# A change to a kernel

A Trainium2 kernel in Tile for eight cores. Each change is traced through the code before it is run; then its result is given, and at the end why.

## The inputs

From the reference program:

~~~python
kernel_name = 'mk_prb_d2_jaxref_r4_d173a2'
~~~

The reference program's inputs, by name, type and shape, before any split over the cores:

~~~text
L0_attn_x: bfloat16 [8, 512, 256]
L0_attn_Wqkv: bfloat16 [16, 256, 48]
L0_attn_bqkv: bfloat16 [16, 48]
L0_attn_Wout: bfloat16 [256, 256]
L0_attn_bout: bfloat16 [256]
L0_ffn_gate_w: bfloat16 [8, 256]
L0_ffn_gate_b: bfloat16 [8]
L0_ffn_w1: bfloat16 [8, 256, 352]
L0_ffn_b1: bfloat16 [8, 352]
L0_ffn_w3: bfloat16 [8, 256, 352]
L0_ffn_b3: bfloat16 [8, 352]
L0_ffn_w2: bfloat16 [8, 352, 256]
L0_ffn_b2: bfloat16 [8, 256]
L0_ffn_sw1: bfloat16 [256, 352]
L0_ffn_sb1: bfloat16 [352]
L0_ffn_sw3: bfloat16 [256, 352]
L0_ffn_sb3: bfloat16 [352]
L0_ffn_sw2: bfloat16 [352, 256]
L0_ffn_sb2: bfloat16 [256]
L1_attn_Wz: bfloat16 [4, 256, 64]
L1_attn_bz: bfloat16 [4, 64]
L1_attn_Wh: bfloat16 [4, 256, 64]
L1_attn_bh: bfloat16 [4, 64]
L1_attn_Wg: bfloat16 [256, 256]
L1_attn_bg: bfloat16 [256]
L1_ffn_gate: bfloat16 [8, 256]
L1_ffn_corr_bias: bfloat16 [8]
L1_ffn_w1: bfloat16 [8, 128, 128]
L1_ffn_w2: bfloat16 [8, 128, 128]
L1_ffn_fc1_w: bfloat16 [128, 256]
L1_ffn_fc2_w: bfloat16 [256, 128]
L1_ffn_up_w: bfloat16 [1024, 256]
L1_ffn_down_w: bfloat16 [256, 1024]
~~~

## The kernel

This version passes the check below.

~~~python
import concourse.bass as bass
import concourse.tile as tile
from concourse import mybir
from concourse.masks import make_identity
BF = mybir.dt.bfloat16
F16 = mybir.dt.float16
F32 = mybir.dt.float32
ACT = mybir.ActivationFunctionType
ALU = mybir.AluOpType
AX = mybir.AxisListType
H0 = 352
NCH = 25
def input_shard_spec():
    return {"L0_attn_x": (("core_a", "core_b", "hbm"), None, None)}
def kernel(tc: tile.TileContext, ins: dict, outs: list) -> None:
    nc = tc.nc
    out = outs[0]
    ins = {k: v[:] for k, v in ins.items()}
    nosync = mybir.DependencyInfo(mybir.DependencyClass.NoSync, mybir.DependencyReason.DATA)
    def bc(ap, shape):
        return ap.to_broadcast(shape)
    with (
        tc.sbuf_pool(name="const", bufs=1) as cp,
        tc.sbuf_pool(name="work", bufs=1) as wp,
        tc.psum_pool(name="psS", bufs=4) as psS,
        tc.psum_pool(name="psU", bufs=2) as psU,
        tc.psum_pool(name="psV", bufs=2) as psV,
        tc.sbuf_pool(name="l0", bufs=1) as p0,
    ):
        attcm = tc.sbuf_pool(name="att", bufs=1)
        pa = attcm.__enter__()
        cur = [pa]
        def ptS(shape, dt=F32):
            return psS.tile(shape, dt, tag="S", name="S")
        def ptX(shape, dt=F32):
            return psU.tile(shape, dt, tag="U", name="U")
        def ptV(shape, dt=F32):
            return psV.tile(shape, dt, tag="V", name="V")
        xs = cp.tile([128, 4, 256], BF, name="xs")
        xsrc = ins["L0_attn_x"].rearrange("o (t p) d -> p (o t) d", p=128)
        for t in range(0, 4, 2):
            nc.sync.dma_start(out=xs[:, t:t + 2, :], in_=xsrc[:, t:t + 2, :])
        def flat(n, c=128):
            a = ins[n].flatten() if len(ins[n].shape) > 1 else ins[n]
            return a.rearrange("(r c) -> r c", c=c)
        prowA = cp.tile([40, 128], BF, name="prowA")
        bq = ins["L0_attn_bqkv"].rearrange("(g i) e -> g i e", i=4)
        prow3 = prowA.rearrange("p (i e) -> p i e", i=4)
        q2 = nc.scalar
        q2.dma_start(out=prow3[0:4], in_=bq[:, :, 0:32])
        q2.dma_start(out=prow3[4:8], in_=bq[:, :, 16:48])
        q2.dma_start(out=prowA[8:24, :], in_=flat("L0_ffn_gate_w"))
        q2.dma_start(out=prowA[24:40, :], in_=flat("L1_ffn_gate"))
        wqkv = pa.tile([128, 2, 16, 48], BF, name="wqkv")
        for k in range(2):
            nc.sync.dma_start(
                out=wqkv[:, k],
                in_=ins["L0_attn_Wqkv"][:, k * 128:(k + 1) * 128, :].rearrange("h p e -> p h e"),
            )
        bvrow = cp.tile([1, 16, 16], BF, name="bvrow")
        nc.sync.dma_start(out=bvrow[:], in_=ins["L0_attn_bqkv"][:, 32:48].rearrange("(o h) e -> o h e", o=1))
        prow = cp.tile([64, 128], BF, name="prow")
        nc.vector.memset(prow[:], 0.0)
        q2 = nc.sync
        for nm, r0 in (("1", 0), ("3", 25)):
            q2.dma_start(out=prow[r0:r0 + 22, :], in_=flat("L0_ffn_b" + nm))
            q2.dma_start(out=prow[r0 + 22:r0 + 24, :], in_=ins["L0_ffn_sb" + nm][0:256].rearrange("(r c) -> r c", c=128))
            q2.dma_start(out=prow[r0 + 24:r0 + 25, 0:96], in_=ins["L0_ffn_sb" + nm][256:352].rearrange("(r c) -> r c", c=96))
        gb0 = cp.tile([128, 8], BF, name="gb0")
        q2.dma_start(out=gb0[:], in_=ins["L0_ffn_gate_b"].partition_broadcast(128))
        w1s = p0.tile([128, 2, 9 * H0], BF, name="w1s")
        w3s = p0.tile([128, 2, 9 * H0], BF, name="w3s")
        w2s = p0.tile([128, NCH, 256], BF, name="w2s")
        for (dst, nm) in ((w3s, "L0_ffn_sw3"), (w1s, "L0_ffn_sw1")):
            nc.sync.dma_start(out=dst[:, :, 8 * H0:9 * H0], in_=ins[nm].rearrange("(k p) h -> p k h", p=128))
        def load_up(e0, n=2):
            for (dst, nm) in ((w3s, "L0_ffn_w3"), (w1s, "L0_ffn_w1")):
                for k in range(2):
                    nc.sync.dma_start(
                        out=dst[:, k, e0 * H0:(e0 + n) * H0].rearrange("p (e h) -> p e h", e=n),
                        in_=ins[nm][e0:e0 + n, k * 128:(k + 1) * 128, :].rearrange("e p h -> p e h"),
                    )
        load_up(0)
        l1w2 = pa.tile([128, 8, 128], BF, name="l1w2")
        nc.sync.dma_start(out=l1w2[:], in_=ins["L1_ffn_w2"].rearrange("e p c -> p e c"))
        for e0 in (2, 4, 6):
            load_up(e0)
        upT = cp.tile([128, 2, 1024], BF, name="upT")
        dnT = cp.tile([128, 8, 256], BF, name="dnT")
        w1T = cp.tile([128, 8, 128], BF, name="w1T")
        fcT = cp.tile([128, 4, 128], BF, name="fcT")
        wouts = p0.tile([128, 2, 256], BF, name="wouts")
        nc.sync.dma_start(out=wouts[:], in_=ins["L0_attn_Wout"].rearrange("(k p) d -> p k d", p=128))
        nc.sync.dma_start(out=w2s[:, 22:24, :], in_=ins["L0_ffn_sw2"][0:256, :].rearrange("(c p) d -> p c d", p=128))
        nc.sync.dma_start(out=w2s[0:96, 24, :], in_=ins["L0_ffn_sw2"][256:352, :])
        w2f = ins["L0_ffn_w2"].rearrange("e h d -> (e h) d").rearrange("(c p) d -> p c d", p=128)
        nc.sync.dma_start(out=w2s[:, 0:11, :], in_=w2f[:, 0:11, :])
        nc.sync.dma_start(out=w2s[:, 11:22, :], in_=w2f[:, 11:22, :])
        nc.sync.dma_start_transpose(out=upT[:], in_=ins["L1_ffn_up_w"])
        nc.sync.dma_start_transpose(out=dnT[:], in_=ins["L1_ffn_down_w"])
        nc.sync.dma_start_transpose(out=w1T[:].rearrange("p e c -> p (e c)"), in_=ins["L1_ffn_w1"].rearrange("e p c -> (e p) c"))
        nc.sync.dma_start_transpose(out=fcT[:, 0:2, :], in_=ins["L1_ffn_fc1_w"])
        nc.sync.dma_start_transpose(out=fcT[:, 2:4, :].rearrange("p a b -> p (a b)"), in_=ins["L1_ffn_fc2_w"])
        b2c = cp.tile([10, 256], BF, name="b2c")
        q2.dma_start(out=b2c[0:8, :], in_=ins["L0_ffn_b2"][:, :])
        q2.dma_start(out=b2c[8:9, :], in_=ins["L0_ffn_sb2"].rearrange("(r c) -> r c", r=1))
        q2.dma_start(out=b2c[9:10, :], in_=ins["L0_attn_bout"].rearrange("(r c) -> r c", r=1))
        prow1 = cp.tile([6, 128], BF, name="prow1")
        q2.dma_start(out=prow1[0:2, :], in_=flat("L1_attn_bz"))
        q2.dma_start(out=prow1[2:4, :], in_=flat("L1_attn_bh"))
        q2.dma_start(out=prow1[4:6, :], in_=flat("L1_attn_bg"))
        gb1 = cp.tile([128, 8], BF, name="gb1")
        q2.dma_start(out=gb1[:], in_=ins["L1_ffn_corr_bias"].partition_broadcast(128))
        wz = cp.tile([128, 2, 4, 64], BF, name="wz")
        wh = cp.tile([128, 2, 4, 64], BF, name="wh")
        for k in range(2):
            nc.sync.dma_start(out=wz[:, k], in_=ins["L1_attn_Wz"][:, k * 128:(k + 1) * 128, :].rearrange("n p c -> p n c"))
            nc.sync.dma_start(out=wh[:, k], in_=ins["L1_attn_Wh"][:, k * 128:(k + 1) * 128, :].rearrange("n p c -> p n c"))
        wg = cp.tile([128, 2, 256], BF, name="wg")
        nc.sync.dma_start(out=wg[:], in_=ins["L1_attn_Wg"].rearrange("(k p) d -> p k d", p=128))
        half = cp.tile([128, 4], F32, name="half")
        nc.gpsimd.memset(half[:], -0.5)
        idf = cp.tile([128, 128], F32, name="idf")
        make_identity(nc, idf[:])
        idh = cp.tile([128, 128], F16, name="idh")
        nc.gpsimd.tensor_copy(idh[:], idf[:])
        idb = cp.tile([128, 128], BF, name="idb")
        nc.gpsimd.tensor_copy(idb[:], idf[:])
        iot = cp.tile([128, 8], F32, name="iot")
        nc.gpsimd.iota(iot[:], pattern=[[-1, 8]], base=8, channel_multiplier=0, allow_small_or_imprecise_dtypes=True)
        onesr = cp.tile([1, 128], BF, name="onesr")
        nc.gpsimd.memset(onesr[:], 1.0)
        vaug = pa.tile([128, 4, 16, 17], BF, name="vaug")
        nc.gpsimd.memset(vaug[:, :, :, 16:17], 1.0)
        rwT = cp.tile([10, 512], F16, name="rwT")
        nc.gpsimd.memset(rwT[:], 1.0)
        sel = cp.tile([8, 8, 128], F16, name="sel")
        nc.gpsimd.memset(sel[:], 1.0)
        nc.gpsimd.affine_select(out=sel[:], in_=sel[:], pattern=[[-1, 8], [0, 128]], compare_op=ALU.is_equal, fill=0.0, base=0, channel_multiplier=1)
        def small(nm, shape, dt=F32):
            return wp.tile(list(shape), dt, name=nm)
        def layernorm_T(src, t0, nt, xnT, lo, pfx):
            st = small(pfx + "st", (128, nt, 6))
            mv = small(pfx + "mv", (128, nt, 2))
            ve = small(pfx + "ve", (128, nt))
            rs = small(pfx + "rs", (128, nt))
            xh = cur[0].tile([128, nt, 256], F16, name=pfx + "xh")
            xl = cur[0].tile([128, nt, 256], F16, name=pfx + "xl")
            for t in range(nt):
                nc.vector.bn_stats(st[:, t, :], src[:, t, :])
                nc.vector.bn_aggr(mv[:, t, :], st[:, t, :])
            nc.vector.tensor_scalar(out=ve[:], in0=mv[:, :, 1], scalar1=1e-5, scalar2=None, op0=ALU.add)
            nc.gpsimd.tensor_tensor(out=rs[:], in0=ve[:], in1=half[:, 0:nt], op=ALU.pow)
            for t in range(nt):
                nc.vector.tensor_scalar(out=xh[:, t, :], in0=src[:, t, :], scalar1=mv[:, t, 0:1], scalar2=rs[:, t:t + 1], op0=ALU.subtract, op1=ALU.mult)
            for u in range(0, nt, 2):
                pt = ptS([128, 2, 256], F16)
                for t in range(2):
                    for k in range(2):
                        nc.tensor.transpose(pt[:, k, t * 128:(t + 1) * 128], xh[:, u + t, k * 128:(k + 1) * 128], idh[:])
                s = slice((t0 + u) * 128, (t0 + u + 2) * 128)
                nc.scalar.activation(xnT[:, 0, s], pt[:, 0, :], ACT.Copy)
                nc.vector.tensor_copy(xnT[:, 1, s], pt[:, 1, :])
            for u in range(0, nt, 2):
                xf = cur[0].tile([128, 2, 256], F32, name=pfx + "xf", bufs=2)
                for t in range(2):
                    nc.vector.tensor_scalar(out=xf[:, t, :], in0=src[:, u + t, :], scalar1=mv[:, u + t, 0:1], scalar2=rs[:, u + t:u + t + 1], op0=ALU.subtract, op1=ALU.mult)
                nc.gpsimd.tensor_tensor(out=xl[:, u:u + 2, :], in0=xf[:], in1=xh[:, u:u + 2, :], op=ALU.subtract)
            s = slice(t0 * 128, (t0 + nt) * 128)
            pt = ptX([128, 2, nt * 128], F16)
            for t in range(nt):
                for k in range(2):
                    nc.tensor.transpose(pt[:, k, t * 128:(t + 1) * 128], xl[:, t, k * 128:(k + 1) * 128], idh[:])
            nc.vector.tensor_copy(lo[:, :, s], pt[:])
        def router_logits(xnT, lo, t0, nt, gT):
            lp = ptX([128, nt, 8])
            for t in range(nt):
                n = 0
                for src in (xnT, lo):
                    for k in range(2):
                        nc.tensor.matmul(lp[:, t, :], lhsT=src[:, k, (t0 + t) * 128:(t0 + t + 1) * 128], rhs=gT[:, k::2], start=(n == 0), stop=(n == 3))
                        n += 1
            return lp
        def top2(v, nt, pfx):
            sh = [128, nt, 8]
            cur = v
            ohs = []
            for i in range(2):
                m = small(f"{pfx}m{i}", (128, nt))
                nc.vector.tensor_reduce(out=m[:], in_=cur[:], axis=AX.X, op=ALU.max)
                eq = small(f"{pfx}eq{i}", sh)
                nc.vector.tensor_tensor(out=eq[:], in0=cur[:], in1=bc(m[:].unsqueeze(2), sh), op=ALU.is_equal)
                tt = small(f"{pfx}t{i}", sh)
                nc.vector.tensor_tensor(out=tt[:], in0=eq[:], in1=bc(iot[:].unsqueeze(1), sh), op=ALU.mult)
                mm = small(f"{pfx}mm{i}", (128, nt))
                nc.vector.tensor_reduce(out=mm[:], in_=tt[:], axis=AX.X, op=ALU.max)
                oh = small(f"{pfx}oh{i}", sh)
                nc.vector.tensor_tensor(out=oh[:], in0=tt[:], in1=bc(mm[:].unsqueeze(2), sh), op=ALU.is_equal)
                ohs.append(oh)
                if i == 0:
                    v2 = small(f"{pfx}v2", sh)
                    nc.vector.scalar_tensor_tensor(out=v2[:], in0=oh[:], scalar=-1e30, in1=cur[:], op0=ALU.mult, op1=ALU.add)
                    cur = v2
            msk = small(f"{pfx}msk", sh)
            nc.vector.tensor_tensor(out=msk[:], in0=ohs[0][:], in1=ohs[1][:], op=ALU.add)
            return msk
        def weights_T(w, dst, nt):
            tp = ptX([8, nt * 128], F16)
            for t in range(nt):
                nc.tensor.transpose(tp[:, t * 128:(t + 1) * 128], w[:, t, :], idh[:])
            nc.vector.tensor_copy(dst, tp[:])
        wu = ptX([128, 512])
        for i in range(14):
            nc.tensor.matmul(wu[:, 0:128], lhsT=idb[:], rhs=idb[:], start=True, stop=True)
        xnT = cp.tile([128, 2, 512], F16, name="xnT")
        xlo = pa.tile([128, 2, 512], F16, name="xlo")
        layernorm_T(xs, 0, 4, xnT, xlo, "a")
        pp = ptX([128, 40], BF)
        nc.tensor.transpose(pp[:], prowA[:], idb[0:40, 0:40])
        pcA = cp.tile([128, 8], F32, name="pcA")
        nc.scalar.activation(pcA[:], pp[:, 0:8], ACT.Copy)
        gTs = cp.tile([128, 32], BF, name="gTs")
        nc.scalar.activation(gTs[:], pp[:, 8:40], ACT.Copy)
        wqk = pa.tile([128, 2, 2, 16, 32], BF, name="wqk")
        for k in range(2):
            nc.vector.tensor_copy(wqk[:, k, 0], wqkv[:, k, :, 0:32])
            nc.vector.tensor_copy(wqk[:, k, 1], wqkv[:, k, :, 16:48])
        qT = pa.tile([128, 4, 512], BF, name="qT")
        kT = pa.tile([128, 4, 512], BF, name="kT")
        for g in range(4):
            qk = [ptS([128, 512]), ptS([128, 512])]
            for j in range(2):
                for k in range(2):
                    nc.tensor.matmul(qk[j][:], lhsT=wqk[:, k, j, 4 * g:4 * g + 4, :], rhs=xnT[:, k, :], start=(k == 0), stop=(k == 1))
            nc.vector.tensor_scalar(out=qT[:, g, :], in0=qk[0][:], scalar1=pcA[:, g:g + 1], scalar2=None, op0=ALU.add)
            nc.scalar.activation(kT[:, g, :], qk[1][:], ACT.Identity, bias=pcA[:, 4 + g:5 + g])
        for tp in range(2):
            vp = ptX([128, 2, 256])
            for t2 in range(2):
                t = tp * 2 + t2
                for k in range(2):
                    nc.tensor.matmul(vp[:, t2, :], lhsT=xnT[:, k, t * 128:(t + 1) * 128], rhs=wqkv[:, k, :, 32:48], start=(k == 0), stop=False)
                nc.tensor.matmul(vp[:, t2, :], lhsT=onesr[:], rhs=bvrow[:], start=False, stop=True)
            nc.vector.tensor_copy(vaug[:, 2 * tp:2 * tp + 2, :, 0:16], vp[:].rearrange("p t (h e) -> p t h e", e=16))
        y = cp.tile([128, 4, 256], BF, name="y")
        exps = []
        ls = cp.tile([128, 4, 4, 4], F32, name="ls")
        def sc_mm(S, off, g, i, j):
            w = 512 - 128 * j
            nc.tensor.matmul(
                S[:, off:off + w],
                lhsT=kT[32 * i:32 * i + 16, g, 128 * j:128 * (j + 1)],
                rhs=qT[32 * i:32 * i + 16, g, 128 * j:512],
                start=True, stop=True, tile_position=(32 * i, 0),
            )
        def do_exp(S, nm, step):
            P = pa.tile([128, 512], BF, tag="pt", name=nm, bufs=22)
            exps.append(nc.scalar.activation(P[:], S[:], ACT.Exp, scale=0.25))
            v = P[:].rearrange("p (q c) -> p q c", c=128)[:, 0::step, :]
            nc.gpsimd.affine_select(out=v, in_=v, pattern=[[0, -(-4 // step)], [1, 128]], compare_op=ALU.is_ge, fill=0.0, base=0, channel_multiplier=-1)
            return P
        pp = ptX([128, 64], BF)
        nc.tensor.transpose(pp[:], prow[:], idb[0:64, 0:64])
        pc = cp.tile([128, 64], F32, name="pc")
        nc.vector.tensor_copy(pc[:], pp[:])
        silus = []
        order = [22, 23, 24] + list(range(22))
        slot = {}
        pairs = [[22, 23], [24]] + [[c, c + 1] for c in range(0, 22, 2)]
        for pi, grp in enumerate(pairs):
            for b, c in enumerate(grp):
                slot[c] = (pi, b)
        g_all = p0.tile([128, NCH, 512], F16, name="g_all")
        def csize(c):
            return 96 if c == 24 else 128
        uts = {}
        def up_chunk(c, early):
            pi, b = slot[c]
            if pi not in uts:
                uts[pi] = p0.tile([128, 2, 512], F32, name="ut", bufs=6)
            ut = uts[pi]
            M = csize(c)
            h3 = wp.tile([128, 512], F32, name="h3", bufs=2)
            pt = ptX if early else ptS
            hb, ha = pt([128, 512]), pt([128, 512])
            for (h, ws) in ((hb, w3s), (ha, w1s)):
                for k in range(2):
                    nc.tensor.matmul(h[:M], lhsT=ws[:, k, 128 * c:128 * c + M], rhs=xnT[:, k, :], start=(k == 0), stop=(k == 1))
            if early:
                nc.vector.tensor_scalar(out=h3[:M, :], in0=hb[:M], scalar1=pc[:M, 25 + c:26 + c], scalar2=None, op0=ALU.add)
            else:
                nc.scalar.activation(h3[:M, :], hb[:M], ACT.Identity, bias=pc[:M, 25 + c:26 + c])
            nc.vector.scalar_tensor_tensor(out=ut[:M, b, :], in0=ha[:M], scalar=pc[:M, c:c + 1], in1=h3[:M, :], op0=ALU.add, op1=ALU.mult)
        def silu_pair(pi):
            ut = uts[pi]
            grp = pairs[pi]
            M = csize(grp[0])
            n = len(grp)
            if grp[0] >= 22:
                si = nc.scalar.activation(g_all[:M, grp[0]:grp[0] + n, :], ut[:M, 0:n, :], ACT.Silu)
            else:
                si = nc.scalar.activation(ut[:M, 0:n, :], ut[:M, 0:n, :], ACT.Silu)
                for b, c in enumerate(grp):
                    eng = nc.gpsimd if b == 1 else nc.vector
                    eng.tensor_tensor(out=g_all[:, c, :], in0=ut[:, b, :], in1=rwb[:, chunk_rw[c], :], op=ALU.mult)
            silus.append(si)
            tc.add_manual_dep(si.ins, exps[-1].ins.name, nosync, reason="act tables")
        def route():
            sh4 = [128, 4, 8]
            lp = router_logits(xnT, xlo, 0, 4, gTs[:, 0:16])
            rm = small("rm", (128, 4))
            nc.vector.tensor_reduce(out=rm[:], in_=lp[:], axis=AX.X, op=ALU.max)
            rl = small("rl", sh4)
            nc.vector.tensor_tensor(out=rl[:], in0=lp[:], in1=bc(rm[:].unsqueeze(2), sh4), op=ALU.subtract)
            re = small("re", sh4)
            exps.append(nc.scalar.activation(re[:], rl[:], ACT.Exp))
            rsum = small("rsum", (128, 4))
            nc.vector.tensor_reduce(out=rsum[:], in_=re[:], axis=AX.X, op=ALU.add)
            nc.vector.reciprocal(rsum[:], rsum[:])
            sc = small("sc", sh4)
            nc.vector.tensor_tensor(out=sc[:], in0=re[:], in1=bc(rsum[:].unsqueeze(2), sh4), op=ALU.mult)
            bs = small("bs", sh4)
            nc.vector.tensor_tensor(out=bs[:], in0=sc[:], in1=bc(gb0[:].unsqueeze(1), sh4), op=ALU.add)
            msk = top2(bs, 4, "r0")
            rw0 = small("rw0", sh4, dt=F16)
            nc.vector.tensor_tensor(out=rw0[:], in0=sc[:], in1=msk[:], op=ALU.mult)
            weights_T(rw0, rwT[0:8, :], 4)
            rwd = nc.dram_tensor("rw_scratch", [8, 512], F16)
            nc.sync.dma_start(out=rwd[:, :], in_=rwT[0:8, :])
            rwb = p0.tile([128, 14, 512], F16, name="rwb")
            nc.sync.dma_start(out=rwb[:, 0:8, :], in_=rwd[:, :].partition_broadcast(128))
            chunk_rw = {}
            nmix = 8
            for c in range(22):
                ea, eb = (128 * c) // H0, (128 * c + 127) // H0
                if ea == eb:
                    chunk_rw[c] = ea
                else:
                    pb = eb * H0 - 128 * c
                    nc.sync.dma_start(out=rwb[0:pb, nmix, :], in_=rwd[ea, :].partition_broadcast(pb))
                    nc.sync.dma_start(out=rwb[pb:128, nmix, :], in_=rwd[eb, :].partition_broadcast(128 - pb))
                    chunk_rw[c] = nmix
                    nmix += 1
            return rwb, chunk_rw
        EARLY = {1: [22], 2: [23], 3: [24], 5: [0], 6: [1], 7: [2], 8: [3]}
        step = [0]
        def fill():
            n = step[0]
            step[0] += 1
            for c in EARLY.get(n, ()):
                up_chunk(c, True)
        for G in range(2):
            blk = {}
            for gg in range(2):
                g = 2 * G + gg
                Ss = [ptS([128, 512]) for _ in range(4)]
                for i in range(4):
                    sc_mm(Ss[i], 0, g, i, 0)
                for i in range(4):
                    blk[(g, i, 0)] = (do_exp(Ss[i], f"p0_{g}{i}", 4), 0)
                if g == 0:
                    rwb, chunk_rw = route()
                fill()
                Ss = [ptS([128, 512]) for _ in range(4)]
                for j, off in ((1, 0), (3, 384)):
                    for i in range(4):
                        sc_mm(Ss[i], off, g, i, j)
                for i in range(4):
                    P = do_exp(Ss[i], f"p1_{g}{i}", 3)
                    blk[(g, i, 1)] = (P, 0)
                    blk[(g, i, 3)] = (P, 384)
                fill()
            Ss = [ptS([128, 512]) for _ in range(4)]
            for gg in range(2):
                for i in range(4):
                    sc_mm(Ss[i], 256 * gg, 2 * G + gg, i, 2)
            for i in range(4):
                P = do_exp(Ss[i], f"p2_{G}{i}", 2)
                for gg in range(2):
                    blk[(2 * G + gg, i, 2)] = (P, 256 * gg)
            fill()
            for gg in range(2):
                g = 2 * G + gg
                pv = ptV([128, 4, 4, 17])
                for i in range(4):
                    for t in range(4):
                        for j in range(t + 1):
                            P, off = blk[(g, i, j)]
                            o = off + (t - j) * 128
                            nc.tensor.matmul(pv[:, t, i, :], lhsT=P[:, o:o + 128], rhs=vaug[:, j, 4 * g + i, :], start=(j == 0), stop=(j == t))
                nc.vector.reciprocal(ls[:, g], pv[:, :, :, 16])
                for t in range(4):
                    nc.vector.tensor_tensor(
                        out=y[:, t, 64 * g:64 * g + 64].rearrange("p (h e) -> p h e", e=16),
                        in0=pv[:, t, :, 0:16], in1=bc(ls[:, g, t, :].unsqueeze(2), [128, 4, 16]), op=ALU.mult)
        x1 = cp.tile([128, 4, 256], F32, name="x1")
        accs = [None, None]
        def down_start(h):
            accs[h] = ptV([128, 2, 256])
            for t2 in range(2):
                t = 2 * h + t2
                nc.tensor.matmul(accs[h][:, t2, :], lhsT=rwT[:, t * 128:(t + 1) * 128], rhs=b2c[:], start=(t2 == 0), stop=False, skip_group_check=True)
        def down_pair(h, pi):
            for c in pairs[pi]:
                M = csize(c)
                for t2 in range(2):
                    t = 2 * h + t2
                    nc.tensor.matmul(accs[h][:, t2, :], lhsT=g_all[:M, c, t * 128:(t + 1) * 128], rhs=w2s[:M, c, :], start=False, stop=False, skip_group_check=True)
        def down_end(h):
            for t2 in range(2):
                t = 2 * h + t2
                for k in range(2):
                    nc.tensor.matmul(accs[h][:, t2, :], lhsT=yT[:, k, t * 128:(t + 1) * 128], rhs=wouts[:, k, :], start=False, stop=(k == 1), skip_group_check=True)
            for t2 in range(2):
                t = 2 * h + t2
                nc.vector.tensor_tensor(out=x1[:, t, :], in0=accs[h][:, t2, :], in1=xs[:, t, :], op=ALU.add)
        down_start(0)
        late = [c for c in order if not any(c in v for v in EARLY.values())]
        todo = 0
        for pi in range(len(pairs)):
            silu_pair(pi)
            for c in late[2 * pi:2 * pi + 2]:
                up_chunk(c, False)
            if pi >= 4:
                down_pair(0, todo)
                todo += 1
        while todo < len(pairs):
            down_pair(0, todo)
            todo += 1
        pre = small("pre", (1, 1))
        pi_ = nc.scalar.activation(pre[:], half[0:1, 0:1], ACT.Sigmoid)
        tc.add_manual_dep(pi_.ins, silus[-1].ins.name, nosync, reason="act tables")
        yT = p0.tile([128, 2, 512], BF, name="yT")
        yp = ptX([128, 2, 512], BF)
        for t in range(4):
            for k in range(2):
                nc.tensor.transpose(yp[:, k, t * 128:(t + 1) * 128], y[:, t, k * 128:(k + 1) * 128], idb[:])
        nc.vector.tensor_copy(yT[:], yp[:])
        cE = cp.tile([128, 8, 256], BF, name="cE")
        for e0 in range(0, 8, 2):
            cpz = ptX([128, 2, 256])
            for e in range(2):
                nc.tensor.matmul(cpz[:, e, :], lhsT=l1w2[:, e0 + e, :], rhs=fcT[:, 2:4, :].rearrange("p a b -> p (a b)"), start=True, stop=True)
            nc.vector.tensor_copy(cE[:, e0:e0 + 2, :], cpz[:])
        pp = ptX([128, 6], BF)
        nc.tensor.transpose(pp[:], prow1[:], idb[0:6, 0:6])
        pc1 = cp.tile([128, 6], F32, name="pc1")
        nc.vector.tensor_copy(pc1[:], pp[:])
        attcm.__exit__(None, None, None)
        l1cm = tc.sbuf_pool(name="l1", bufs=1, reuse_waits="tile")
        p1 = l1cm.__enter__()
        cur[0] = p1
        xnT1 = p1.tile([128, 2, 512], F16, name="xnT1")
        xlo1 = p1.tile([128, 2, 512], F16, name="xlo1")
        hT = p1.tile([128, 2, 512], F16, name="hT")
        mine = p1.tile([128, 4, 256], BF, name="mine")
        every = p1.tile([128, 2, 8, 512], BF, name="every")
        sh2 = [128, 2, 8]
        def ln1(h):
            layernorm_T(x1[:, 2 * h:2 * h + 2, :], 2 * h, 2, xnT1, xlo1, "b")
        def mix(h):
            tk = slice(256 * h, 256 * h + 256)
            lp = router_logits(xnT1, xlo1, 2 * h, 2, gTs[:, 16:32])
            zh = [ptS([128, 2, 256]), ptS([128, 2, 256])]
            for n, (ws, c) in enumerate(((wz, 0), (wz, 1), (wh, 0), (wh, 1))):
                for k in range(2):
                    nc.tensor.matmul(zh[n // 2][:, n % 2, :], lhsT=ws[:, k, 2 * c:2 * c + 2, :], rhs=xnT1[:, k, tk], start=(k == 0), stop=(k == 1))
            s1 = small("s1", sh2)
            nc.scalar.activation(s1[:], lp[:], ACT.Sigmoid)
            za = p1.tile([128, 2, 256], F32, name="za", bufs=1)
            zz = p1.tile([128, 2, 256], F32, name="zz", bufs=2)
            bb = p1.tile([128, 2, 256], F32, name="bb", bufs=2)
            for c in range(2):
                nc.scalar.activation(zz[:, c, :], zh[0][:, c, :], ACT.Sigmoid, bias=pc1[:, c:c + 1])
            sf = small("sf", sh2)
            nc.vector.tensor_tensor(out=sf[:], in0=s1[:], in1=bc(gb1[:].unsqueeze(1), sh2), op=ALU.add)
            v5 = sf[:].rearrange("p t (g a b) -> p (t g) a b", g=2, a=2)
            hi = small("hi", (128, 4, 2))
            lw = small("lw", (128, 4, 2))
            nc.vector.tensor_tensor(out=hi[:], in0=v5[:, :, :, 0], in1=v5[:, :, :, 1], op=ALU.max)
            nc.vector.tensor_tensor(out=lw[:], in0=v5[:, :, :, 0], in1=v5[:, :, :, 1], op=ALU.min)
            t1 = small("t1", (128, 4))
            t2_ = small("t2_", (128, 4))
            t3 = small("t3", (128, 4))
            nc.vector.tensor_tensor(out=t1[:], in0=hi[:, :, 0], in1=hi[:, :, 1], op=ALU.max)
            nc.vector.tensor_tensor(out=t2_[:], in0=hi[:, :, 0], in1=hi[:, :, 1], op=ALU.min)
            nc.vector.tensor_tensor(out=t3[:], in0=lw[:, :, 0], in1=lw[:, :, 1], op=ALU.max)
            nc.vector.tensor_tensor(out=t2_[:], in0=t2_[:], in1=t3[:], op=ALU.max)
            gs = small("gs", (128, 2, 2))
            nc.vector.tensor_tensor(out=gs[:].rearrange("p t g -> p (t g)"), in0=t1[:], in1=t2_[:], op=ALU.add)
            gm = small("gm", (128, 2, 2))
            nc.vector.tensor_tensor(out=gm[:, :, 0], in0=gs[:, :, 0], in1=gs[:, :, 1], op=ALU.is_ge)
            nc.vector.tensor_tensor(out=gm[:, :, 1], in0=gs[:, :, 0], in1=gs[:, :, 1], op=ALU.is_lt)
            sm = small("sm", sh2)
            nc.vector.tensor_tensor(out=sm[:].rearrange("p t (g a) -> p (t g) a", g=2), in0=sf[:].rearrange("p t (g a) -> p (t g) a", g=2),
                                    in1=bc(gm[:].rearrange("p t g -> p (t g)").unsqueeze(2), [128, 4, 4]), op=ALU.mult)
            msk = top2(sm, 2, "r1")
            wr = small("wr", sh2)
            nc.vector.tensor_tensor(out=wr[:], in0=s1[:], in1=msk[:], op=ALU.mult)
            wsum = small("wsum", (128, 2))
            nc.vector.tensor_reduce(out=wsum[:], in_=wr[:], axis=AX.X, op=ALU.add)
            nc.vector.tensor_scalar(out=wsum[:], in0=wsum[:], scalar1=1e-20, scalar2=None, op0=ALU.add)
            nc.vector.reciprocal(wsum[:], wsum[:])
            wn = small("wn", sh2, dt=F16)
            nc.vector.tensor_tensor(out=wn[:], in0=wr[:], in1=bc(wsum[:].unsqueeze(2), sh2), op=ALU.mult)
            wT1 = p1.tile([8, 256], F16, name="wT1", bufs=2)
            weights_T(wn, wT1[:], 2)
            nc.gpsimd.tensor_scalar(out=za[:], in0=zz[:], scalar1=-1.0, scalar2=1.0, op0=ALU.mult, op1=ALU.add)
            for c in range(2):
                nc.vector.scalar_tensor_tensor(out=bb[:, c, :], in0=zh[1][:, c, :], scalar=pc1[:, 2 + c:3 + c], in1=zz[:, c, :], op0=ALU.add, op1=ALU.mult)
            for c in range(2):
                init = 0.0 if h == 0 else hT[:, c, 255:256]
                nc.vector.tensor_tensor_scan(out=hT[:, c, tk], data0=za[:, c, :], data1=bb[:, c, :], initial=init, op0=ALU.mult, op1=ALU.add)
            r2s = []
            for c0 in range(0, 8, 2):
                up = ptS([128, 2, 256])
                for b in range(2):
                    c = c0 + b
                    for k in range(2):
                        nc.tensor.matmul(up[:, b, :], lhsT=upT[:, k, 128 * c:128 * (c + 1)], rhs=xnT1[:, k, tk], start=(k == 0), stop=(k == 1))
                r = p1.tile([128, 2, 256], BF, name="r", bufs=4)
                nc.scalar.activation(r[:], up[:], ACT.Relu)
                r2 = p1.tile([128, 2, 256], BF, name="r2", bufs=6)
                (nc.gpsimd if c0 % 4 else nc.vector).tensor_tensor(out=r2[:], in0=r[:], in1=r[:], op=ALU.mult)
                r2s.append(r2)
            lt = ptX([128, 256])
            for k in range(2):
                nc.tensor.matmul(lt[:], lhsT=fcT[:, k, :], rhs=xnT1[:, k, tk], start=(k == 0), stop=(k == 1))
            latT = p1.tile([128, 256], F16, name="latT", bufs=2)
            nc.scalar.activation(latT[:], lt[:], ACT.Copy)
            acc = ptV([128, 2, 256])
            first = [True]
            def accmm(t2, lhsT, rhs, sl=slice(0, 256), last=False):
                nc.tensor.matmul(acc[:, t2, sl], lhsT=lhsT, rhs=rhs, start=first[0], stop=last, skip_group_check=True)
                first[0] = False
            for c in range(8):
                for t2 in range(2):
                    accmm(t2, r2s[c // 2][:, c % 2, t2 * 128:(t2 + 1) * 128], dnT[:, c, :])
            gp = ptX([128, 2, 256])
            gt = p1.tile([128, 2, 256], F16, name="gt", bufs=2)
            gh = p1.tile([128, 2, 256], F16, name="gh", bufs=2)
            for c in range(2):
                for k in range(2):
                    nc.tensor.matmul(gp[:, c, :], lhsT=wg[:, k, 128 * c:128 * (c + 1)], rhs=hT[:, k, tk], start=(k == 0), stop=(k == 1))
            for c in range(2):
                nc.scalar.activation(gt[:, c, :], gp[:, c, :], ACT.Sigmoid, bias=pc1[:, 4 + c:5 + c])
            nc.vector.tensor_tensor(out=gh[:], in0=gt[:], in1=hT[:, :, tk], op=ALU.mult)
            return wT1, latT, acc, accmm, gh
        def experts(h, st):
            wT1, latT, acc, accmm, gh = st
            for e0 in range(0, 8, 2):
                wb_ps = ptS([128, 2, 256])
                for b in range(2):
                    nc.tensor.matmul(wb_ps[:, b, :], lhsT=sel[:, e0 + b, :], rhs=wT1[:], start=True, stop=True)
                wb = p1.tile([128, 2, 256], BF, name="wb", bufs=2)
                nc.scalar.activation(wb[:], wb_ps[:], ACT.Copy)
                up = ptS([128, 2, 256])
                for b in range(2):
                    nc.tensor.matmul(up[:, b, :], lhsT=w1T[:, e0 + b, :], rhs=latT[:], start=True, stop=True)
                r = p1.tile([128, 2, 256], BF, name="r", bufs=4)
                nc.scalar.activation(r[:], up[:], ACT.Relu)
                rr = p1.tile([128, 2, 256], BF, name="rr", bufs=2)
                nc.vector.tensor_tensor(out=rr[:], in0=r[:], in1=wb[:], op=ALU.mult)
                rq = p1.tile([128, 2, 256], BF, name="rq", bufs=2)
                nc.vector.tensor_tensor(out=rq[:], in0=rr[:], in1=r[:], op=ALU.mult)
                for b in range(2):
                    for t2 in range(2):
                        accmm(t2, rq[:, b, t2 * 128:(t2 + 1) * 128], cE[:, e0 + b, :])
            for t2 in range(2):
                for c in range(2):
                    accmm(t2, gh[:, c, t2 * 128:(t2 + 1) * 128], idh[:], slice(c * 128, (c + 1) * 128), last=(c == 1))
            for t2 in range(2):
                t = 2 * h + t2
                nc.vector.tensor_tensor(out=mine[:, t, :], in0=acc[:, t2, :], in1=x1[:, t, :], op=ALU.add)
            ev = every[:, h]
            with tc.collective(replica_groups=[list(range(8))], shared_outs=[ev], sems=1) as cc:
                (recv,) = cc.sems
                cc.remote_dma_broadcast_einops(ev, mine[:, 2 * h:2 * h + 2, :].rearrange("p t d -> p (t d)"), remote_sem=recv, repeat="R p f -> S p R f")
                cc.wait_inc(recv, 16, acquire=[ev])
            for t in range(2):
                row = 256 * h + 128 * t
                nc.sync.dma_start(out=out[:, row:row + 128, :].rearrange("r p d -> p r d"), in_=ev[:, :, 256 * t:256 * t + 256])
        down_end(0)
        ln1(0)
        sts = [mix(0)]
        down_start(1)
        for pi in range(len(pairs)):
            down_pair(1, pi)
        down_end(1)
        ln1(1)
        sts.append(mix(1))
        experts(0, sts[0])
        experts(1, sts[1])
        l1cm.__exit__(None, None, None)
~~~

## The check

Each version is built for the chip and then run in the instruction-level simulator with its race detector on. The run must end, and the outputs must be finite and agree with the reference within bounds. A version can fail by a data race, a semaphore race, a deadlock, NaN or inf, wrong values, a read of memory that it has not written, or a refusal by the build. The simulator fills memory that was never written with NaN and refuses most reads of bytes that still belong to an earlier tile. Tile gives a tile its slot at its first write; tiles of one tag take their slots in the order in which the code first writes them, while other ready work may be reordered; a deadlock over slots is found when the kernel is built.

## Change 1, to the kernel above

~~~diff
--- before.py
+++ after.py
@@ -234,14 +234,6 @@
                     nc.tensor.matmul(qk[j][:], lhsT=wqk[:, k, j, 4 * g:4 * g + 4, :], rhs=xnT[:, k, :], start=(k == 0), stop=(k == 1))
             nc.vector.tensor_scalar(out=qT[:, g, :], in0=qk[0][:], scalar1=pcA[:, g:g + 1], scalar2=None, op0=ALU.add)
             nc.scalar.activation(kT[:, g, :], qk[1][:], ACT.Identity, bias=pcA[:, 4 + g:5 + g])
-        for tp in range(2):
-            vp = ptX([128, 2, 256])
-            for t2 in range(2):
-                t = tp * 2 + t2
-                for k in range(2):
-                    nc.tensor.matmul(vp[:, t2, :], lhsT=xnT[:, k, t * 128:(t + 1) * 128], rhs=wqkv[:, k, :, 32:48], start=(k == 0), stop=False)
-                nc.tensor.matmul(vp[:, t2, :], lhsT=onesr[:], rhs=bvrow[:], start=False, stop=True)
-            nc.vector.tensor_copy(vaug[:, 2 * tp:2 * tp + 2, :, 0:16], vp[:].rearrange("p t (h e) -> p t h e", e=16))
         y = cp.tile([128, 4, 256], BF, name="y")
         exps = []
         ls = cp.tile([128, 4, 4, 4], F32, name="ls")
@@ -254,15 +246,11 @@
                 start=True, stop=True, tile_position=(32 * i, 0),
             )
         def do_exp(S, nm, step):
-            P = pa.tile([128, 512], BF, tag="pt", name=nm, bufs=22)
+            P = pa.tile([128, 512], BF, tag="pt", name=nm, bufs=16)
             exps.append(nc.scalar.activation(P[:], S[:], ACT.Exp, scale=0.25))
             v = P[:].rearrange("p (q c) -> p q c", c=128)[:, 0::step, :]
             nc.gpsimd.affine_select(out=v, in_=v, pattern=[[0, -(-4 // step)], [1, 128]], compare_op=ALU.is_ge, fill=0.0, base=0, channel_multiplier=-1)
             return P
-        pp = ptX([128, 64], BF)
-        nc.tensor.transpose(pp[:], prow[:], idb[0:64, 0:64])
-        pc = cp.tile([128, 64], F32, name="pc")
-        nc.vector.tensor_copy(pc[:], pp[:])
         silus = []
         order = [22, 23, 24] + list(range(22))
         slot = {}
@@ -274,23 +262,24 @@
         def csize(c):
             return 96 if c == 24 else 128
         uts = {}
-        def up_chunk(c, early):
+        h3s = {}
+        def up_half(c, half, early):
             pi, b = slot[c]
             if pi not in uts:
                 uts[pi] = p0.tile([128, 2, 512], F32, name="ut", bufs=6)
-            ut = uts[pi]
             M = csize(c)
-            h3 = wp.tile([128, 512], F32, name="h3", bufs=2)
-            pt = ptX if early else ptS
-            hb, ha = pt([128, 512]), pt([128, 512])
-            for (h, ws) in ((hb, w3s), (ha, w1s)):
-                for k in range(2):
-                    nc.tensor.matmul(h[:M], lhsT=ws[:, k, 128 * c:128 * c + M], rhs=xnT[:, k, :], start=(k == 0), stop=(k == 1))
+            ws = w1s if half else w3s
+            h = ptX([128, 512]) if early else ptS([128, 512])
+            for k in range(2):
+                nc.tensor.matmul(h[:M], lhsT=ws[:, k, 128 * c:128 * c + M], rhs=xnT[:, k, :], start=(k == 0), stop=(k == 1))
+            if half:
+                nc.vector.scalar_tensor_tensor(out=uts[pi][:M, b, :], in0=h[:M], scalar=pc[:M, c:c + 1], in1=h3s[c][:M, :], op0=ALU.add, op1=ALU.mult)
+                return
+            h3s[c] = wp.tile([128, 512], F32, name="h3", bufs=2)
             if early:
-                nc.vector.tensor_scalar(out=h3[:M, :], in0=hb[:M], scalar1=pc[:M, 25 + c:26 + c], scalar2=None, op0=ALU.add)
+                nc.vector.tensor_scalar(out=h3s[c][:M, :], in0=h[:M], scalar1=pc[:M, 25 + c:26 + c], scalar2=None, op0=ALU.add)
             else:
-                nc.scalar.activation(h3[:M, :], hb[:M], ACT.Identity, bias=pc[:M, 25 + c:26 + c])
-            nc.vector.scalar_tensor_tensor(out=ut[:M, b, :], in0=ha[:M], scalar=pc[:M, c:c + 1], in1=h3[:M, :], op0=ALU.add, op1=ALU.mult)
+                nc.scalar.activation(h3s[c][:M, :], h[:M], ACT.Identity, bias=pc[:M, 25 + c:26 + c])
         def silu_pair(pi):
             ut = uts[pi]
             grp = pairs[pi]
@@ -305,7 +294,7 @@
                     eng.tensor_tensor(out=g_all[:, c, :], in0=ut[:, b, :], in1=rwb[:, chunk_rw[c], :], op=ALU.mult)
             silus.append(si)
             tc.add_manual_dep(si.ins, exps[-1].ins.name, nosync, reason="act tables")
-        def route():
+        def route_a():
             sh4 = [128, 4, 8]
             lp = router_logits(xnT, xlo, 0, 4, gTs[:, 0:16])
             rm = small("rm", (128, 4))
@@ -324,12 +313,14 @@
             msk = top2(bs, 4, "r0")
             rw0 = small("rw0", sh4, dt=F16)
             nc.vector.tensor_tensor(out=rw0[:], in0=sc[:], in1=msk[:], op=ALU.mult)
+            return rw0
+        chunk_rw = {}
+        rwb = p0.tile([128, 14, 512], F16, name="rwb")
+        def route_b(rw0):
             weights_T(rw0, rwT[0:8, :], 4)
             rwd = nc.dram_tensor("rw_scratch", [8, 512], F16)
             nc.sync.dma_start(out=rwd[:, :], in_=rwT[0:8, :])
-            rwb = p0.tile([128, 14, 512], F16, name="rwb")
             nc.sync.dma_start(out=rwb[:, 0:8, :], in_=rwd[:, :].partition_broadcast(128))
-            chunk_rw = {}
             nmix = 8
             for c in range(22):
                 ea, eb = (128 * c) // H0, (128 * c + 127) // H0
@@ -341,58 +332,80 @@
                     nc.sync.dma_start(out=rwb[pb:128, nmix, :], in_=rwd[eb, :].partition_broadcast(128 - pb))
                     chunk_rw[c] = nmix
                     nmix += 1
-            return rwb, chunk_rw
-        EARLY = {1: [22], 2: [23], 3: [24], 5: [0], 6: [1], 7: [2], 8: [3]}
-        step = [0]
-        def fill():
-            n = step[0]
-            step[0] += 1
-            for c in EARLY.get(n, ()):
-                up_chunk(c, True)
-        for G in range(2):
-            blk = {}
-            for gg in range(2):
-                g = 2 * G + gg
-                Ss = [ptS([128, 512]) for _ in range(4)]
-                for i in range(4):
-                    sc_mm(Ss[i], 0, g, i, 0)
-                for i in range(4):
-                    blk[(g, i, 0)] = (do_exp(Ss[i], f"p0_{g}{i}", 4), 0)
-                if g == 0:
-                    rwb, chunk_rw = route()
-                fill()
-                Ss = [ptS([128, 512]) for _ in range(4)]
-                for j, off in ((1, 0), (3, 384)):
-                    for i in range(4):
-                        sc_mm(Ss[i], off, g, i, j)
-                for i in range(4):
-                    P = do_exp(Ss[i], f"p1_{g}{i}", 3)
-                    blk[(g, i, 1)] = (P, 0)
-                    blk[(g, i, 3)] = (P, 384)
-                fill()
-            Ss = [ptS([128, 512]) for _ in range(4)]
-            for gg in range(2):
-                for i in range(4):
-                    sc_mm(Ss[i], 256 * gg, 2 * G + gg, i, 2)
-            for i in range(4):
-                P = do_exp(Ss[i], f"p2_{G}{i}", 2)
-                for gg in range(2):
-                    blk[(2 * G + gg, i, 2)] = (P, 256 * gg)
-            fill()
-            for gg in range(2):
-                g = 2 * G + gg
-                pv = ptV([128, 4, 4, 17])
-                for i in range(4):
-                    for t in range(4):
-                        for j in range(t + 1):
-                            P, off = blk[(g, i, j)]
-                            o = off + (t - j) * 128
-                            nc.tensor.matmul(pv[:, t, i, :], lhsT=P[:, o:o + 128], rhs=vaug[:, j, 4 * g + i, :], start=(j == 0), stop=(j == t))
+        def v_proj(tp):
+            vp = ptX([128, 2, 256])
+            for t2 in range(2):
+                t = tp * 2 + t2
+                for k in range(2):
+                    nc.tensor.matmul(vp[:, t2, :], lhsT=xnT[:, k, t * 128:(t + 1) * 128], rhs=wqkv[:, k, :, 32:48], start=(k == 0), stop=False)
+                nc.tensor.matmul(vp[:, t2, :], lhsT=onesr[:], rhs=bvrow[:], start=False, stop=True)
+            nc.vector.tensor_copy(vaug[:, 2 * tp:2 * tp + 2, :, 0:16], vp[:].rearrange("p t (h e) -> p t h e", e=16))
+        def prep_pc():
+            pp = ptX([128, 64], BF)
+            nc.tensor.transpose(pp[:], prow[:], idb[0:64, 0:64])
+            nc.vector.tensor_copy(pc[:], pp[:])
+        pc = cp.tile([128, 64], F32, name="pc")
+        early = order[0:9]
+        halves = [(c, h) for c in early for h in range(2)]
+        PT = {}
+        pvs = {}
+        def unit_scores(u):
+            G, v = divmod(u, 10)
+            tiles = [ptS([128, 512]) for _ in range(2)]
+            ip, w = divmod(v, 5)
+            g, kind = (2 * G + max(w - 1, 0) // 2, (w - 1) % 2) if w else (2 * G, 2)
+            heads = (2 * ip, 2 * ip + 1)
+            parts = {0: ((g, 0, 0),), 1: ((g, 1, 0), (g, 3, 384)), 2: ((g, 2, 0), (g + 1, 2, 256))}[kind]
+            for gq, j, off in parts:
+                for i, S in zip(heads, tiles):
+                    sc_mm(S, off, gq, i, j)
+            for i, S in zip(heads, tiles):
+                P = do_exp(S, f"p{kind}_{g}{i}", (4, 3, 2)[kind])
+                for gq, j, off in parts:
+                    PT[(gq, i, j)] = (P, off)
+        def pv_head(g, i):
+            if g not in pvs:
+                pvs[g] = ptV([128, 4, 4, 17])
+            pv = pvs[g]
+            for t in range(4):
+                for j in range(t + 1):
+                    P, off = PT[(g, i, j)]
+                    o = off + (t - j) * 128
+                    nc.tensor.matmul(pv[:, t, i, :], lhsT=P[:, o:o + 128], rhs=vaug[:, j, 4 * g + i, :], start=(j == 0), stop=(j == t))
+            if i == 3:
                 nc.vector.reciprocal(ls[:, g], pv[:, :, :, 16])
                 for t in range(4):
                     nc.vector.tensor_tensor(
                         out=y[:, t, 64 * g:64 * g + 64].rearrange("p (h e) -> p h e", e=16),
                         in0=pv[:, t, :, 0:16], in1=bc(ls[:, g, t, :].unsqueeze(2), [128, 4, 16]), op=ALU.mult)
+        pv_at = {}
+        for u in range(20):
+            G, v = divmod(u, 10)
+            ip, w = divmod(v, 5)
+            if w in (2, 4):
+                for b in range(2):
+                    pv_at.setdefault(u + 2 + b, []).append((2 * G + w // 4, 2 * ip + b))
+        with tc.manual_schedule(engines={mybir.EngineType.PE}):
+            unit_scores(0)
+            unit_scores(1)
+            for u in range(20):
+                if u == 0:
+                    rw0 = route_a()
+                    prep_pc()
+                elif u < 3:
+                    v_proj(u - 1)
+                else:
+                    up_half(*halves[u - 3], True)
+                if u == 9:
+                    route_b(rw0)
+                for hd in pv_at.get(u, ()):
+                    pv_head(*hd)
+                if u < 18:
+                    unit_scores(u + 2)
+            up_half(*halves[17], True)
+        for u in range(20, 23):
+            for hd in pv_at.get(u, ()):
+                pv_head(*hd)
         x1 = cp.tile([128, 4, 256], F32, name="x1")
         accs = [None, None]
         def down_start(h):
@@ -415,13 +428,14 @@
                 t = 2 * h + t2
                 nc.vector.tensor_tensor(out=x1[:, t, :], in0=accs[h][:, t2, :], in1=xs[:, t, :], op=ALU.add)
         down_start(0)
-        late = [c for c in order if not any(c in v for v in EARLY.values())]
+        late = order[9:]
         todo = 0
         for pi in range(len(pairs)):
             silu_pair(pi)
             for c in late[2 * pi:2 * pi + 2]:
-                up_chunk(c, False)
-            if pi >= 4:
+                up_half(c, 0, False)
+                up_half(c, 1, False)
+            if pi >= 5:
                 down_pair(0, todo)
                 todo += 1
         while todo < len(pairs):
~~~

### Trace

1. Hunks in order.
 - (a) The two-trip `vp` loop (tag U, writes `vaug`) leaves its place before the scores.
 - (b) `do_exp`: tag `pt` goes from 22 to 16 slots of 1024 bytes per partition. The transpose of `prow` into `pc` moves.
 - (c) `up_chunk` becomes `up_half(c, half, early)`: one U or S tile per call, `h3` kept in `h3s[c]`, `ut` written by half 1.
 - (d) `route` splits into `route_a` (logits to `rw0`) and `route_b` (transpose, scratch DRAM, `rwb`). `rwb` and `chunk_rw` are hoisted.
 - (e) The loops over G and gg become 20 units of two S tiles, `pv_head` per head, a `pv_at` table, and `manual_schedule` on PE. `fill` goes.
 - (f) `late = order[9:]`, two `up_half` calls per chunk, and `down_pair` starts at pi 5.

2. Do the units cover every score block? `G, v = divmod(u, 10)`, `ip, w = divmod(v, 5)`.
 - u=0: w=0, kind 2, g=0, parts (0,2,0),(1,2,256), heads 0,1.
 - u=1: w=1, g=0+0//2=0, kind 0.
 - u=2: g=0+1//2=0, kind 1, parts j=1 at 0 and j=3 at 384.
 - u=3: g=0+2//2=1, kind 0. u=4: g=0+3//2=1, kind 1.
 - u=5..9 repeat this with heads 2,3.
 - u=12: G=1, v=2, g=2, kind 1. u=19: v=9, w=4, g=3, kind 1, heads 2,3.

 All of (g,i,j) for g 0..3, i 0..3, j 0..3 get a `PT` entry.

3. Are the S tiles fully written before the exp? Kind 0: j=0 has width 512. Kind 1: 384 at 0 plus 128 at 384. Kind 2: 256 at 0 and 256 at 256. Each fills 512 columns. The masks use `(4, 3, 2)[kind]`: step 4 masks the block at column 0; step 3 masks those at 0 and 384; step 2 masks those at 0 and 256. Those are the diagonal blocks of each part. No NaN column reaches `P`.

4. Can two row tiles meet in one bank? `for i, S in zip(heads, tiles)` gives each head its own S tile, one bank of 2 KiB. Two matmuls into one S tile share the row tile 32*i. A slot changes head only after the exp that reads it, so the row-tile collision of the Trainium skill's PSUM page does not arise inside a unit or between units.

5. When does each PV head run? `pv_at` takes w 2 and 4 and places head b at u+2+b.
 - u=2: (0,0) at 4, (0,1) at 5.
 - u=4: (1,0) at 6, (1,1) at 7.
 - u=7: (0,2) at 9, (0,3) at 10.
 - u=9: (1,2) at 11, (1,3) at 12.
 - u=12: (2,0) at 14, (2,1) at 15. u=14: (3,0) at 16, (3,1) at 17.
 - u=17: (2,2) at 19, (2,3) at 20. u=19: (3,2) at 21, (3,3) at 22.

 `for u in range(20, 23)` picks up 20, 21 and 22, so no head is lost. On trip u, units 0..u+1 have already been emitted, so `PT[(g, i, j)]` exists. At trip 4, head (0,0) needs units 0, 1 and 2.

6. Do 16 `pt` slots suffice with PE held to program order? Unit n is emitted on trip n-2, after that trip's PV heads. Releases: for u0=5m, two tiles on trip u0+4, two on u0+5, three on u0+6, three on u0+7.
 - After trip 3: units 0..5, 12 live.
 - Trip 4: allocated 14, released 2, live 12; peak 14 if the release comes late.
 - Trip 6: 18 minus 7, live 11. Trip 8: 22 minus 10, live 12. Trip 10: 26 minus 14, live 12.
 - Trip 17: 40 minus 30, live 10.

 Demand stays below 16.

7. What if slots went round strictly? Unit 8 would then take unit 0's slots. Head 0's tile of unit 0 is last read by (1,0) on trip 6, before unit 8's scores on that trip. Head 1's tile is last read by (1,1) on trip 7, after them. Does that close a cycle? The waiting instruction is the exp on ScalarE. PE puts unit 8's scores into S without needing `P`, then on trip 7 does an up half and (1,1), whose operands come from units 0, 3 and 4. Nothing there waits on the exp of unit 8. Even the strict reading makes progress.

8. Tag S, four slots: units 0 and 1 take all four. Unit 2, on trip 0, waits for unit 0's exps, which need only free `pt` slots. Later trips are alike.

9. Tag U, two slots. PE order: `lp`, `pp`, `vp` (trip 1), `vp` (trip 2), then one `h` per trip, plus `tp` at trip 9. Each is released by VectorE readers. `lp` goes to `rm` and `rl`. Half 0's `h` goes to `h3s[c]`. Half 1's goes to `ut` and reads an `h3` written earlier. `tp` needs `rw0`, whose chain uses VectorE and one exp, none of which waits on PE work after trip 9. No cycle.

10. Tag V, two slots: `pvs[0]` spans trips 4-10, `pvs[1]` 6-12, `pvs[2]` 14-20, `pvs[3]` 16-22. `pvs[2]` opens after `pvs[0]` was emitted in full, `pvs[3]` after `pvs[1]`. `accs[0]` follows `pvs[2]`. Two live at most.

11. Does spreading the heads break accumulation? Each (t, i) group runs j=0..t without another group of that bank between, and `start` clears bits over the bank, not data. Finished groups keep their values. Head 3 is last in each g, so `if i == 3:` reads a complete bank.

12. Reads against writes. `vaug` columns 0..15 are written by `v_proj(0)` and `v_proj(1)` on trips 1 and 2, ahead of the first PV on trip 4. Column 16 has its memset earlier. `pc` is written by `prep_pc()` on trip 0; its first reader is `up_half(*halves[0], True)` on trip 3. The name `pc` is bound before the loop. The parameter `half` shadows the -0.5 tile only inside `up_half`, and `pre` still reads the tile.

13. Up halves: `early = order[0:9]` is 22, 23, 24, 0..5, giving 18 halves. Trips 3..19 use 0..16, then `halves[17]`. Half 0 precedes half 1 for every chunk. One `h3` is open at a time. M=96 for c=24 on both halves.

14. `ut` slots: early chunks fill pi 0..4, five of six. In the late loop, pi=0 runs silu 0 then chunks 6,7 (uts[5]); pi=1 chunks 8,9 (uts[6], after silu 0); pi=7 chunks 20,21 (uts[12]). silu 5 finds uts[5] written at trip 0. Chunks 6..21 are all covered. `down_pair(0, 0)` at pi=5 reads `g_all` from silu 0, and the `while` finishes the thirteen pairs.

15. Routing: `route_b` fills `chunk_rw` in place and writes `rwb` before any `silu_pair`. The DRAM write and reads keep their order in the code. `exps[-1]` at the silus is unit 19's last exp. No buffer grows; `att` shrinks by 6 KiB.

16. `tc.manual_schedule` is a builder call whose body is not printed. It fixes PE to an order found free of cycles above.

17. Weighing: no certain or possible fault was met. The riskiest new access is the exp of unit 8 into a `pt` slot under 16 slots with PE order fixed. It is closed by `pv_at.setdefault(u + 2 + b, [])`, which places every freeing PV head where it needs no later exp. The forecast is a pass, with residual doubt on the unseen builder call.

Verdict before the run: it passes the check (chance of passing: 85 in 100).

### Result

The version passed the check.

## Why change 1 passed

A near version deadlocked:

~~~text
concourse.bass_interp.DeadlockException: Deadlock detected!
Tile p0_22_593 (needed by I-594, InstActivation from kernel.py::250) is waiting for a slot of tag 'pt' of pool 'att' (bufs=22); all of that tag's slots are held by p0_00_341, p0_01_344, p0_02_351, p0_03_354, p0_10_460, p0_11_463, p0_12_476, p0_13_479, p0_20_557, p0_21_560, p1_00_422, p1_01_425, p1_02_442, p1_03_445, p1_10_492, p1_11_495, p1_12_509, p1_13_512, p2_00_525, p2_01_528, p2_02_543, p2_03_546.
[cut]
~~~

From that version to this one:

~~~diff
--- before.py
+++ after.py
@@ -247,5 +247,5 @@
             )
         def do_exp(S, nm, step):
-            P = pa.tile([128, 512], BF, tag="pt", name=nm, bufs=22)
+            P = pa.tile([128, 512], BF, tag="pt", name=nm, bufs=16)
             exps.append(nc.scalar.activation(P[:], S[:], ACT.Exp, scale=0.25))
             v = P[:].rearrange("p (q c) -> p q c", c=128)[:, 0::step, :]
@@ -353,5 +353,6 @@
             G, v = divmod(u, 10)
             tiles = [ptS([128, 512]) for _ in range(2)]
-            g, kind, ip = (2 * G + v // 4, (v % 4) // 2, v % 2) if v < 8 else (2 * G, 2, v - 8)
+            ip, w = divmod(v, 5)
+            g, kind = (2 * G + max(w - 1, 0) // 2, (w - 1) % 2) if w else (2 * G, 2)
             heads = (2 * ip, 2 * ip + 1)
             parts = {0: ((g, 0, 0),), 1: ((g, 1, 0), (g, 3, 384)), 2: ((g, 2, 0), (g + 1, 2, 256))}[kind]
@@ -378,4 +379,11 @@
                         out=y[:, t, 64 * g:64 * g + 64].rearrange("p (h e) -> p h e", e=16),
                         in0=pv[:, t, :, 0:16], in1=bc(ls[:, g, t, :].unsqueeze(2), [128, 4, 16]), op=ALU.mult)
+        pv_at = {}
+        for u in range(20):
+            G, v = divmod(u, 10)
+            ip, w = divmod(v, 5)
+            if w in (2, 4):
+                for b in range(2):
+                    pv_at.setdefault(u + 2 + b, []).append((2 * G + w // 4, 2 * ip + b))
         with tc.manual_schedule(engines={mybir.EngineType.PE}):
             unit_scores(0)
@@ -391,12 +399,12 @@
                 if u == 9:
                     route_b(rw0)
-                if 12 <= u < 20:
-                    pv_head(*divmod(u - 12, 4))
+                for hd in pv_at.get(u, ()):
+                    pv_head(*hd)
                 if u < 18:
                     unit_scores(u + 2)
             up_half(*halves[17], True)
-        for g in range(2, 4):
-            for i in range(4):
-                pv_head(g, i)
+        for u in range(20, 23):
+            for hd in pv_at.get(u, ()):
+                pv_head(*hd)
         x1 = cp.tile([128, 4, 256], F32, name="x1")
         accs = [None, None]
~~~

The easiest place to break is tag `pt`. With `tc.manual_schedule(engines={mybir.EngineType.PE})`, PE keeps the written order, and an exp tile is freed only by the PV matmuls that read it.

In the near version `if 12 <= u < 20:` starts PV at trip 12. Units 0 to 10 fill all 22 slots, and the message lists exactly those 22 holders. `p0_22`, the first tile of unit 11, finds none free. Its S tile stays held. Unit 13's scores, on trip 11, need the S slots of unit 11, so PE likely stops there, ahead of the PV heads that would free `pt`. The message names the tag and the holders; the PE half of the cycle is read from the code.

The passing version computes `ip, w = divmod(v, 5)`, so two heads finish all blocks of both g within five units, and `pv_at.setdefault(u + 2 + b, [])` runs their PV from trip 4. Releases are 2, 2, 3 and 3 tiles on trips 4 to 7, and again on 9 to 12. Live tiles stay at 12 or below after each trip, 14 at most within one, under `bufs=16`. No head reads a tile whose scores come later in PE order. The deciding rule is that a tile waits for a free slot of its tag, shown by the message.

On a chip. No chip run of this version is shown, and a pass in the simulator leaves that open.

The trace in hindsight. The forecast was right. Steps 5 to 7 decided it: the table of PV trips, the count of live `pt` tiles, and the check that unit 8's exp blocks nothing PE needs first. Recounted: 12 live after trip 3, 14 allocated and 2 released at trip 4, 18 minus 7 at trip 6, 26 minus 14 at trip 10, 40 minus 30 at trip 17. All agree. Step 16 rested on the unprinted body of `tc.manual_schedule`; the pass shows that the builder accepts it with this order. The pass also settles, for the build, that 16 slots suffice.

To carry over. When an engine's order is fixed by hand and a tag's `bufs` is cut, count live tiles trip by trip, and check that the instructions which free a slot stand in that order before any instruction that needs the blocked tile's work.
